# A change to a kernel

A Trainium2 kernel in Tile. Each change is traced through the code before it is run; then its result is given, and at the end why.

## The inputs

The reference program's inputs, by name, type and shape:

~~~text
x: float32 [2, 1024, 256]
cond_2048: float32 [2, 512]
cond_1024: float32 [2, 256]
mask_BxS_ik0: int32 [2, 1024]
mask_BxS_ff1: float32 [2, 1024]
L0_cond_ln_g: float32 [256]
L0_cond_ln_b: float32 [256]
L0_cond_ada_w: float32 [768, 512]
L0_cond_ada_b: float32 [768]
L0_cond_in_proj_w: float32 [1024, 256]
L0_cond_conv_w: float32 [512, 4]
L0_cond_conv_b: float32 [512]
L0_cond_x_proj_w: float32 [96, 512]
L0_cond_dt_proj_w: float32 [512, 64]
L0_cond_dt_proj_b: float32 [512]
L0_cond_A_log: float32 [512, 16]
L0_cond_D_param: float32 [512]
L0_cond_out_proj_w: float32 [256, 512]
L1_cond_norm1_g: float32 [256]
L1_cond_norm1_b: float32 [256]
L1_cond_norm2_g: float32 [256]
L1_cond_norm2_b: float32 [256]
L1_cond_Wx: float32 [512, 256]
L1_cond_bx: float32 [512]
L1_cond_Wz: float32 [512, 256]
L1_cond_bz: float32 [512]
L1_cond_Wf: float32 [256, 512]
L1_cond_bf: float32 [256]
L1_cond_Wada: float32 [768, 512]
L1_cond_bada: float32 [768]
L1_cond_Wc1: float32 [512, 512]
L1_cond_bc1: float32 [512]
L1_cond_Wc2: float32 [512, 512]
L1_cond_bc2: float32 [512]
L1_cond_Wdbc1: float32 [96, 512]
L1_cond_Wdt1: float32 [512, 64]
L1_cond_bdt1: float32 [512]
L1_cond_Alog1: float32 [512, 16]
L1_cond_Dp1: float32 [512]
L1_cond_Wdbc2: float32 [96, 512]
L1_cond_Wdt2: float32 [512, 64]
L1_cond_bdt2: float32 [512]
L1_cond_Alog2: float32 [512, 16]
L1_cond_Dp2: float32 [512]
L2_cond_norm_scale: float32 [256]
L2_cond_norm_bias: float32 [256]
L2_cond_Wq: float32 [256, 256]
L2_cond_bq: float32 [256]
L2_cond_Wk: float32 [256, 256]
L2_cond_bk: float32 [256]
L2_cond_Wv: float32 [256, 256]
L2_cond_bv: float32 [256]
L2_cond_film_emb_W: float32 [512, 512]
L2_cond_film_emb_b: float32 [512]
L2_cond_film_norm_scale: float32 [256]
L2_cond_film_norm_bias: float32 [256]
L2_cond_film_out_W: float32 [256, 256]
L2_cond_film_out_b: float32 [256]
L3_cond_norm_w: float32 [256]
L3_cond_norm_b: float32 [256]
L3_cond_q_w: float32 [256, 256]
L3_cond_q_b: float32 [256]
L3_cond_k_w: float32 [256, 256]
L3_cond_k_b: float32 [256]
L3_cond_v_w: float32 [256, 256]
L3_cond_v_b: float32 [256]
L3_cond_emb_w: float32 [512, 512]
L3_cond_emb_b: float32 [512]
L3_cond_sb_norm_w: float32 [256]
L3_cond_sb_norm_b: float32 [256]
L3_cond_out_w: float32 [256, 256]
L3_cond_out_b: float32 [256]
~~~

## The kernel

This version passes the check below. Parts that the changes do not touch are left out, as marked.

~~~python
from contextlib import ExitStack
import concourse.bass as bass
import concourse.tile as tile
from concourse import mybir
from concourse._compat import with_exitstack
from concourse.bass import ts
from concourse.bass_utils import run_bass_kernel_spmd
from concourse.masks import make_identity
F32 = mybir.dt.float32
I32 = mybir.dt.int32
AF = mybir.ActivationFunctionType
ALU = mybir.AluOpType
AX = mybir.AxisListType
B, T, D, DI, N, R = 2, 1024, 256, 512, 16, 64
H, DH = 16, 16
P = 128
NT = T // P
NS, DS = 4, 32
# ... lines 19 to 25 stand in the diff
for _name, _n in (
    ("ln_g0", 2), ("ln_b0", 2), ("ada_b0", 4), ("conv_w", 16), ("conv_b", 4),
    ("dt_b0", 4), ("D0", 4), ("Alog0", 64),
    ("n2g", 2), ("n2b", 2), ("bx", 4), ("bz", 4), ("bc1", 4), ("bc2", 4),
    ("dt_b1", 4), ("dt_b2", 4), ("D1", 4), ("D2", 4), ("Alog1", 64), ("Alog2", 64),
    ("ng2", 2), ("nb2", 2), ("bk2", 2), ("bv2", 2), ("emb_b2", 4), ("fg2", 2), ("fb2", 2),
    ("ng3", 2), ("nb3", 2), ("bq3", 4), ("bk3", 4), ("emb_b3", 4), ("fg3", 2), ("fb3", 2),
# ... lines 33 to 36 left out
_ROWS = {n: i for i, n in enumerate(("bf1", "bq2", "bo2", "bv3", "bo3"))}
@with_exitstack
def kernel_body(ctx: ExitStack, tc: tile.TileContext, a: dict, out: bass.AP):
    nc = tc.nc
    const = ctx.enter_context(tc.tile_pool(name="const", bufs=1))
    wp = ctx.enter_context(tc.tile_pool(name="wp", bufs=1))
    act = ctx.enter_context(tc.tile_pool(name="act", bufs=15))
    hbp = ctx.enter_context(tc.tile_pool(name="hbp", bufs=8))
    small = ctx.enter_context(tc.tile_pool(name="small", bufs=2))
    dram = ctx.enter_context(tc.tile_pool(name="dram", bufs=1, space=bass.MemoryType.DRAM))
    home = [act]
    def abuf(shape=(P, T), dtype=F32, pool=None):
        return (pool or home[0]).tile(list(shape), dtype, tag="act", name="act_t")
    psum = []
    def wide():
        return psum[-1].tile([P, T], F32, tag="dA", name="dA_t", bufs=2)
    def bank(tag=None):
        tag = tag or mode["bank"]
        return psum[-1].tile([P, 512], F32, tag=tag, name=f"{tag}_t", bufs=banks[tag])
    banks = {"bank": 2, "ys": 2, "av": 1, "sc": 6}
    mode = {"bank": "bank", "part": False, "least": 640}
    def hb():
        return hbp.tile([P, T], F32, tag="hb", name="hb_t")
    def dbuf(shape, name):
        return dram.tile(list(shape), F32, tag=name, name=name)
    work = [0]
    def mm(o, w, x, **kw):
        work[0] += x.shape[-1]
        nc.tensor.matmul(o, w, x, **kw)
# ... lines 66 to 71 stand in the diff
    nc.sync.dma_start(cT, a["condT"])
    mcol_i = const.tile([P, B * NT], I32, tag="mcol_i", name="mcol_i")
    nc.sync.dma_start(mcol_i, a["mask_i_cols"])
    ident = const.tile([P, P], F32, tag="ident", name="ident")
    make_identity(nc, ident)
# ... lines 77 to 84 left out
    blk3 = blk.rearrange("p (j i) -> p j i", i=DH)
    nc.gpsimd.affine_select(
        out=blk3, in_=blk3, compare_op=ALU.is_ge, fill=0.0, base=0,
        pattern=[[-DH, 8], [0, DH]], channel_multiplier=1,
# ... lines 89 to 94 left out
    nc.vector.tensor_reduce(fold, ident.rearrange("p (c n) -> p c n", n=NS), AX.X, ALU.add)
    keep = const.tile([P, B * NT], F32, tag="keep", name="keep")
    nc.vector.tensor_scalar(keep, mcol_i, 1.0, None, ALU.not_equal)
    def col(name, i=0, n=1):
        at, size = _COLS[name]
        assert i + n <= size
        return cols[:, at + i : at + i + n]
    def row(name):
        t = small.tile([P, D], F32, tag="row", name="row", bufs=1)
        nc.sync.dma_start(t, a["rows"][0, ts(_ROWS[name], D)].partition_broadcast(P))
        return t
    negA = []
    for i in range(3):
        t = const.tile([P, 64], F32, tag=f"negA{i}", name=f"negA{i}")
        nc.scalar.activation(t, col(f"Alog{i}", 0, 64), AF.Exp)
        nc.vector.tensor_scalar_mul(t, t, -1.0)
# ... lines 111 to 116 stand in the diff
        tiles = []
        for k in range(4):
            t = abuf((P, width))
            nc.sync.dma_start(t, a[name][ts(k, P), :width])
            tiles.append(t)
        return tiles
    def cond_cols(w, bias, n, aff):
        o = const.tile([P, n, B], F32, tag=f"cc_{bias}", name=f"cc_{bias}")
        ps = bank()
        for c in range(n):
            for k in range(4):
                mm(
                    ps[:, c * B : (c + 1) * B], w[k][:, ts(c, P)], sc[:, k, :],
# ... lines 130 to 132 left out
        nc.vector.tensor_tensor(
            o, ps[:, : n * B].rearrange("p (c b) -> p c b", b=B),
# ... lines 135 to 139 left out
        ps = bank()
# ... lines 141 to 162 left out
    cond = {"gate1": [], "s1": [], "o1": []}
    def cond_first():
        w = load_k("ada_w0", 2 * D)
        for _ in cond_cols(w, "ada_b0", 4, (2, 0, "ln_g0", "ln_b0", "aff0")):
# ... lines 167 to 181 left out
    def cond_later():
# ... lines 183 to 190 left out
        for b in range(B):
# ... lines 192 to 194 left out
            yield from cond_rows(w, scb, brow, 2 * D, b, f"gate1_{b}", cond["gate1"])
            o, s = made
            t = small_t((P, 2, D), "t2", 1)[:, 0, :]
            nc.gpsimd.tensor_scalar(s, s, 1.0, None, ALU.add)
            nc.gpsimd.tensor_tensor(t, s, g1[:, 1, :], ALU.mult)
            nc.gpsimd.tensor_tensor(o, o, t, ALU.add)
            nc.gpsimd.tensor_tensor(s, s, g1[:, 0, :], ALU.mult)
            cond["s1"].append(s)
            cond["o1"].append(o)
            yield
    def cond_last():
        for i in (2, 3):
            w = load_k(f"emb_w{i}", 2 * D)
            yield 4 * T
            yield from cond_cols(
# ... lines 210 to 227 stand in the diff
    def pipe(*pairs):
        last = None
        for make, use in pairs:
            if last is not None:
                last[0](last[1])
                if mode["part"]:
                    yield
            last = (use, make())
            yield
        last[0](last[1])
        yield
    def stats(src, mv):
        for j in range(4):
            st = small_t((P, 6), "st", 4)
            nc.vector.bn_stats(st, src[:, j, :])
            nc.vector.bn_aggr(mv[:, j, :], st)
    def root(mv):
        r = small_t((P, mv.shape[1]), "rstd", 4)
        nc.scalar.activation(r, mv[:, :, 1], AF.Ln, bias=eps)
        nc.scalar.activation(r, r, AF.Exp, scale=-0.5)
# ... lines 248 to 256 left out
    def scaled(src, r, q):
        o = abuf((P, 4, D))
        for j in range(4):
            nc.scalar.activation(
                o[:, j, :], src[:, j, :], AF.Identity,
                bias=q[:, j : j + 1], scale=r[:, j : j + 1],
# ... lines 263 to 276 left out
    def silu(t):
        nc.scalar.activation(t, t, AF.Silu)
        nc.scalar.preload_act_table_set("natural_log_exp_and_others")
    def channels(src, dst, func, scale, bias, halves=(0, 1)):
        def turn(i, c):
            ps = bank()
            for j in range(4):
                flip(ps[:, ts(j, P)], src[halves.index(i)][:, j, ts(c, P)])
            return ps
        def take(i, c, ps):
            nc.scalar.activation(
                dst[c][:, ts(i, 512)], ps, AF.Identity, bias=bias(c), scale=scale(c)
            )
        yield from pipe(*(
            (lambda i=i, c=c: turn(i, c), lambda ps, i=i, c=c: take(i, c, ps))
            for i in halves for c in range(2)
        ))
        if func is AF.Silu:
            done = slice(512 * halves[0], 512 * halves[-1] + 512)
# ... lines 296 to 303 stand in the diff
                ps, w[k // 2][:, k % 2, ts(m, P)], src[k][:, ts(ch, 512)],
                start=(k == 0), stop=(k == n - 1),
            )
        return ps
    def projected(w, src, func, bias, res, keep=True, to=None, count=None):
        def take(m, ch, ps):
            if ch == 0:
                res.append(abuf())
            kw = {} if bias is None else {"bias": bias(m)}
            nc.scalar.activation(res[-1][:, ts(ch, 512)], ps, AF.Identity, **kw)
        def leave(m):
# ... lines 315 to 325 stand in the diff
            take(m, 0, ps)
            ps = project(w, src, m, 1)
            yield
            take(m, 1, ps)
            if m < 3:
                ps = project(w, src, m + 1, 0)
            if func is AF.Silu:
# ... lines 333 to 335 left out
    def by_position(w, src, t2, bias=None):
        ps = bank().rearrange("p (t d) -> p t d", t=2)
        n = len(src)
        for i in range(2):
            for k in range(n):
                mm(
                    ps[:, i, :], src[k][:, ts(2 * t2 + i, P)], w[:, k, :],
                    start=(k == 0), stop=(bias is None and k == n - 1),
                )
            if bias is not None:
                mm(ps[:, i, :], ones, bias[0:1, :], start=False, stop=True)
        return ps
    def twice(v, n=2):
        return v.unsqueeze(1).to_broadcast([P, n, D])
    def diag(v, name=None, out=None):
        t = small_t((P, P), name) if out is None else out
        nc.scalar.activation(t, ident, AF.Identity, scale=v)
        return t
    def ssm_inputs(key, u, w_xp, w_dt, dt_b, st):
        dbl = abuf((R + 2 * N, T))
        def low(ch):
            ps = bank()
            for k in range(4):
                mm(
                    ps[: R + 2 * N, :], w_xp[:, k, :], u[k][:, ts(ch, 512)],
                    start=(k == 0), stop=(k == 3),
                )
# ... lines 363 to 373 stand in the diff
            mm(ps, w_dt[:, ts(d, P)], dbl[:R, ts(ch, 512)], start=True, stop=True)
            return ps
        def parts(d, ch, ps, dt, dtu):
            nc.scalar.activation(dt[:, ts(ch, 512)], ps, AF.Abs, bias=col(dt_b, d))
            nc.scalar.activation(dtu[:, ts(ch, 512)], ps, AF.Relu, bias=col(dt_b, d))
        ps = high(0, 0)
        yield
        for d in range(4):
            dt, dtu = abuf(), abuf()
            parts(d, 0, ps, dt, dtu)
            ps = high(d, 1)
            yield
            parts(d, 1, ps, dt, dtu)
            yield
            nc.scalar.activation(dt, dt, AF.Exp, scale=-1.0)
            nc.scalar.activation(dt, dt, AF.Ln, bias=one)
            if d < 3:
# ... lines 391 to 410 stand in the diff
            o, xn, AF.Identity, lambda c: s0[:, c, b : b + 1], lambda c: o0[:, c, b : b + 1]
        )
        w_xp, w_dt = weight("xp_w0", 4, R + 2 * N), weight64("dt_w0")
# ... lines 414 to 420 stand in the diff
            def conv(ch):
                ps = bank()
                for j in range(4):
                    lag = j if ch == 0 else 0
                    mm(
# ... lines 426 to 429 left out
            def shifted(ch, ps):
                nc.scalar.activation(t[:, ts(ch, 512)], ps, AF.Identity, bias=col("conv_b", m))
            yield from pipe(
                (lambda: project(w_in[:1], xn, m, 0), lambda ps: nc.scalar.copy(xin[:, :512], ps)),
                (lambda: project(w_in[:1], xn, m, 1), lambda ps: nc.scalar.copy(xin[:, 512:], ps)),
                (lambda: conv(0), lambda ps: shifted(0, ps)),
# ... lines 436 to 442 stand in the diff
            w_in[1:], xn, AF.Silu, None, [], False, st["g"], st["gates"]
        )
    def layer1(b, x0, st1, st2):
        mz = []
        xn = []
# ... lines 448 to 454 stand in the diff
                wz, mz, AF.Identity, lambda m: col(f"bc{i}", m), z, True, st["u"]
            )
            yield from ssm_inputs(f"{i}{b}", z, w_xp, w_dt, f"dt_b{i}", st)
# ... lines 458 to 469 stand in the diff
                nc.vector.tensor_tensor(v, v, twice(cond["s1"][b], 4), ALU.mult)
                nc.gpsimd.tensor_tensor(v, v, twice(cond["o1"][b], 4), ALU.add)
                yield
            o = []
            yield from normed(skip, o)
# ... lines 475 to 481 stand in the diff
                o, xn, AF.Identity, lambda c: col("n2g", c), lambda c: col("n2b", c)
            )
            yield from projected(
                w_z, xn, AF.Identity, lambda m: col("bz", m), mz
            )
            wz1 = way(1)
            st2["g"] = dbuf((DI, T), f"g1{b}")
            yield from projected(
                w_x, xn, AF.Silu, lambda m: col("bx", m), [], False, st2["g"], st2["gates"]
            )
            wz2.append(way(2))
            yield from one_way(1, st1, wz1)
        def second():
# ... lines 495 to 516 stand in the diff
    class Behind:
        def __init__(self):
            self.queue = []
            self.soon = []
            self.credit = 0
        def add(self, *steps):
            self.queue.extend(steps)
        def first(self, steps, slots):
            self.soon.append([slots, steps])
        def step(self):
            while self.queue:
                at = work[0]
                try:
                    least = next(self.queue[0])
                    return max(work[0] - at, least or mode["least"])
                except StopIteration:
# ... lines 533 to 538 stand in the diff
                    self.soon.remove(v)
                    self.queue.insert(0, v[1])
            self.credit = min(self.credit + columns, 2 * T)
            while self.queue and self.credit > 0:
# ... lines 543 to 548 stand in the diff
                self.step()
    behind = Behind()
    class Scan:
        def __init__(self, key, nA, Dp, rev, gate, add=None):
            self.st = {"key": key, "have": [], "gates": []}
            self.nA, self.Dp, self.rev, self.gate, self.add = nA, Dp, rev, gate, add
            self.bc = [[None] * NK, [None] * NK]
            self.sp, self.ys, self.rest = {}, {}, {}
        def load_bc(self, k):
            for w in range(2):
                t = bcp.tile([P, T], F32, tag="bc", name="bc")
                at = w * N + k * NS
                nc.sync.dma_start(
                    t,
                    self.st["bc"][at : at + NS, :].unsqueeze(0).to_broadcast([DS, NS, T]),
                )
                self.bc[w][k] = t
# ... lines 566 to 583 left out
        def halves(self, dram_t, d, cp):
# ... lines 585 to 592 left out
        def decay(self, c, k):
            dA = wide()
            at = c * NK + k
# ... lines 596 to 601 left out
        def tile(self, c, k, dA, e):
            far = k % 2 == 1 and c % 2 == 0
# ... lines 604 to 625 left out
        def fold(self, d, cp, k, es):
            for ch in range(2):
                for j, e in enumerate(es):
                    at = 64 * ch + DS * j
                    nc.tensor.matmul(
                        self.ys[d, cp][at : at + DS, :], fold, e[:, ts(ch, 512)],
                        start=False, stop=(k == NK - 1),
                    )
        def finish(self, d, cp):
            t = yp.tile([P, 512], F32, tag="y", name="y")
            if self.gate:
                nc.vector.tensor_tensor(t, self.ys[d, cp], self.rest[d]["g"], ALU.mult)
            else:
                nc.scalar.copy(t, self.ys[d, cp])
# ... lines 640 to 647 stand in the diff
        ]
        made = {"decay": {}, "inputs": {}}
        def ahead(n, kind):
            if n < 2 * len(pairs):
                i, d, cp, k = pairs[n // 2]
                made[kind][n] = getattr(scans[i], kind)(4 * d + 2 * cp + n % 2, k)
        def fold(p):
            i, d, cp, k = pairs[p]
            if k == 0:
                scans[i].begin(d, cp)
            scans[i].fold(d, cp, k, [made["inputs"].pop(2 * p + j) for j in range(2)])
        def following(p):
            q = p - pairs[p][3] + NK
            if q < len(pairs):
                i, d, cp, _ = pairs[q]
                return scans[i], 4 * d + 2 * cp
        s = scans[0]
        behind.until(lambda: s.st["have"])
# ... lines 666 to 673 left out
        ahead(0, "decay")
        ahead(0, "inputs")
        ahead(1, "inputs")
        ahead(2, "inputs")
        for p, (i, d, cp, k) in enumerate(pairs):
# ... lines 679 to 684 stand in the diff
            if k == 2 and cp == 1:
                if d < 3:
                    s.load_rest(d + 1)
                elif nxt:
                    nxt[0].load_rest(0)
            ahead(2 * p + 3, "inputs")
            ahead(2 * p + 1, "decay")
            behind.slot(rates[i])
# ... lines 693 to 695 left out
            if ended and not scans[ended[0]].gate:
                scans[ended[0]].finish(*ended[1:])
            s.tile(4 * d + 2 * cp, k, made["decay"].pop(2 * p), made["inputs"][2 * p])
            if ended:
                if scans[ended[0]].gate:
                    scans[ended[0]].finish(*ended[1:])
                if ended[0] < i:
                    after[i - 1]()
            if k == 3:
                s.load_gate(d, cp)
# ... lines 706 to 709 left out
            if k == 1 and nxt:
                nxt[0].load_spread(nxt[1] + 1, 1)
            behind.slot(rates[i])
            s.tile(4 * d + 2 * cp + 1, k, made["decay"].pop(2 * p + 1), made["inputs"][2 * p + 1])
            if final and i + 1 < len(scans):
# ... lines 715 to 723 stand in the diff
        hT = [abuf() for _ in range(2)]
        yield from channels(
# ... lines 726 to 738 stand in the diff
        xn.extend(abuf() for _ in range(2))
        yield from channels(o, xn, AF.Identity, lambda c: col(g, c), lambda c: col(bias, c))
    def layer2(b, src, dst):
        while not ready[b]:
            yield 2 * T
        w_qk, w_vo = [weight("w2", 2, 2 * D, 2 * i * D) for i in range(2)]
        w_k = [w_qk[:, :, D:]]
        xn = []
        yield from normed_channels(src, "ng2", "nb2", xn)
        mneg_i, mneg = abuf((P, T), I32), abuf()
        nc.sync.dma_start(mneg_i, a["mask_i"][b].partition_broadcast(P))
        yield 2 * T
        nc.vector.tensor_scalar(mneg, mneg_i, 1.0, NEG, ALU.is_equal, ALU.mult)
        kp = [abuf((P, 4, D)) for _ in range(2)]
        for c in range(2):
            kT = abuf()
            def masked(ch, ps):
                nc.vector.scalar_tensor_tensor(
                    kT[:, ts(ch, 512)], ps, col("bk2", c), mneg[:, ts(ch, 512)],
                    ALU.add, ALU.add,
                )
            yield from pipe(*(
                (lambda ch=ch: project(w_k, xn, c, ch), lambda ps, ch=ch: masked(ch, ps))
                for ch in range(2)
            ))
            mx = small_t((P, 1), "kmx")
            nc.vector.tensor_reduce(mx, kT, AX.X, ALU.max, negate=True)
            yield
            sm = small_t((P, 1), "ksm")
# ... lines 768 to 792 left out
        yield from pipe(*(
            (lambda t2=t2: by_position(w_vo[:, :, 0:D], xn, t2),
             lambda ps, t2=t2: kept(t2, ps))
# ... lines 796 to 800 left out
        for t2 in range(NT // 2):
# ... lines 802 to 826 left out
        at = small.tile([P, 2, P], F32, tag="at", name="at", bufs=1)
# ... lines 828 to 843 left out
        def outer(t2):
            ps = bank()
            for i in range(2):
                for c in range(2):
                    mm(
                        ps[:, ts(2 * i + c, P)], qT[c][:, ts(2 * t2 + i, P)], at[:, c, :],
# ... lines 850 to 852 left out
        def divided(t2, ps):
            nc.vector.tensor_tensor(
                y[t2 // 2][:, ts(t2 % 2, 2), :].rearrange("p t (h e) -> p (t h) e", e=DH),
                ps.rearrange("p (h e) -> p h e", e=DH),
                rq[:, ts(t2, 2), :].rearrange("p t h -> p (t h)").unsqueeze(2)
                .to_broadcast([P, 2 * H, DH]),
                ALU.mult,
            )
        yield from pipe(*(
            (lambda t2=t2: outer(t2), lambda ps, t2=t2: divided(t2, ps))
            for t2 in range(NT // 2)
        ))
        yield from stylize(b, y, "aff2", w_vo[:, :, D:], row("bo2"), src, dst)
    def layer3(b, src, st):
        xn = []
        w_q, w_k = [[weight("qk_w3", 2, DI, at)] for at in (0, DI)]
        w_v = weight("vo_w3", 2, D)
        r_bv3 = row("bv3")
        vs = []
        def zeros():
            for _ in range(NT // 2):
                v = abuf((P, 2, H, 32))
                nc.gpsimd.memset(v, 0.0)
                nc.gpsimd.memset(v[:, :, :, DH : DH + 1], 1.0)
                vs.append(v)
        yield from normed_channels(src, "ng3", "nb3", xn, zeros)
        mrow = abuf((4, T))
        nc.sync.dma_start(mrow, a["mask_f"][b].partition_broadcast(4))
        def masked(t2, ps):
            nc.vector.tensor_tensor(ps, ps, twice(r_bv3), ALU.add)
            for i in range(2):
                nc.scalar.activation(
                    vs[t2][:, i, :, 0:DH], ps[:, i, :].rearrange("p (h e) -> p h e", e=DH),
                    AF.Identity, scale=col("mask3", b * NT + 2 * t2 + i),
                )
            st["v"].append(vs[t2])
        yield from pipe(*(
            (lambda t2=t2: by_position(w_v, xn, t2),
             lambda ps, t2=t2: masked(t2, ps))
            for t2 in range(NT // 2)
        ))
        nc.vector.tensor_scalar(mrow, mrow, 1.0, 1e6, ALU.subtract, ALU.mult)
        for g in range(4):
            qa, ka = [abuf(pool=act if b else None) for _ in range(2)]
            def put(o, ch, bias, ps):
                nc.scalar.activation(o[:, ts(ch, 512)], ps, AF.Identity, bias=bias)
            yield from pipe(
                *((lambda ch=ch: project(w_q, xn, g, ch),
                   lambda ps, ch=ch: put(qa, ch, col("bq3", g), ps)) for ch in range(2)),
# ... lines 902 to 909 stand in the diff
        y = [abuf((P, 4, D))]
        def turn(t):
            ps = bank()
            for g in range(4):
                flip(ps[:, ts(g, P)], st["y"][g][:, ts(t, P)])
            return ps
        def divide(t, ps):
            pv = ps.rearrange("p (h e) -> p h e", e=32)
            rs = small_t((P, H, 1), "rs")
            nc.vector.reciprocal(rs, pv[:, :, DH : DH + 1])
            nc.vector.tensor_tensor(
                y[0][:, t % 4, :].rearrange("p (h e) -> p h e", e=DH),
                pv[:, :, 0:DH], rs.to_broadcast([P, H, DH]), ALU.mult,
            )
        yield from pipe(*(
# ... lines 925 to 928 left out
    def attention(sts, done):
        groups = [(b, g) for b in range(B) for g in range(4)]
        mx, mh = {}, {}
        def qk(n):
# ... lines 933 to 935 left out
        def score(n, step, j, top):
            qa, ka = qk(n)
            r = slice(32 * j, 32 * j + 32)
            at, wide_at = divmod(step, 2) if top else divmod(step, NT)[::-1]
# ... lines 940 to 950 left out
        def maxima(n, half):
# ... lines 952 to 961 left out
            qa = qk(n)[0]
# ... lines 963 to 968 left out
        def sums(part, n, step, es):
# ... lines 970 to 973 left out
            for j in range(4):
                at = (j % 2) * 512 + part * 256
# ... lines 976 to 986 left out
        for n in range(-1, len(groups)):
# ... lines 988 to 990 left out
            for step in range(2 * NT):
# ... lines 992 to 998 left out
                for part in range(2):
# ... lines 1000 to 1018 left out
                    if late is not None:
                        sums(part, *late)
                        if part == 1 and late[0] % 4 == 3 and late[1] == NT - 1:
                            done(late[0] // 4, 0)
                        if part == 1:
                            late = None
                    behind.slot(rate)
                if has_e:
                    late = (n, step, es)
                if step == 2:
                    half1 = None
            if has_m:
                half1 = maxima(n + 1, 1)
            if n in (3, 7):
                for part in range(2):
                    sums(part, *late)
# ... lines 1035 to 1042 stand in the diff
    sts = [{"v": [], "qk": [], "y": []} for _ in range(B)]
    with ExitStack() as s:
        bcp, spread, fin, yp = [
            s.enter_context(tc.tile_pool(name=n, bufs=k))
            for n, k in (("bcp", 8), ("spread", 3), ("fin", 1), ("yp", 2))
        ]
        psum.append(s.enter_context(tc.tile_pool(name="psS", bufs=1, space=bass.MemoryType.PSUM)))
        s00 = Scan("00", negA[0], "D0", False, True)
        s01 = Scan("01", negA[0], "D0", False, True)
        s10 = Scan("10", negA[1], "D1", False, False)
        s20 = Scan("20", negA[2], "D2", True, True, s10)
        s11 = Scan("11", negA[1], "D1", False, False)
        s21 = Scan("21", negA[2], "D2", True, True, s11)
# ... lines 1056 to 1082 stand in the diff
        behind.add(
            cond_first(), p01, cond_later(), p10, p20, cond_last(), p11, p21,
            layer2(0, x2[0], x3[0]), layer3(0, x3[0], sts[0]),
        )
# ... lines 1087 to 1109 stand in the diff
    f = {k: np.asarray(v) for k, v in i.items()}
    def cols(v):
        return v.reshape(-1, P).T
    def cols2(v):
        return v.reshape(-1, P, v.shape[1]).transpose(1, 0, 2).reshape(P, -1)
    def states(v):
        o = v.reshape(DI // DS, DS, NK, NS).transpose(1, 3, 0, 2)
        return o.reshape(P, -1)
    def heads(v, const_at=None):
        o = np.zeros((*v.shape[:-1], H, 32), v.dtype)
        o[..., :DH] = v.reshape(*v.shape[:-1], H, DH)
        if const_at is not None:
# ... lines 1122 to 1187 left out
~~~

## The check

Each version is built for the chip and then run in the instruction-level simulator with its race detector on. The run must end, and the outputs must be finite and agree with the reference within bounds. A version can fail by a data race, a semaphore race, a deadlock, NaN or inf, wrong values, a read of memory that it has not written, or a refusal by the build. The simulator fills memory that was never written with NaN and refuses most reads of bytes that still belong to an earlier tile. Tile gives a tile its slot at its first write; tiles of one tag take their slots in the order in which the code first writes them, while other ready work may be reordered; a deadlock over slots is found when the kernel is built.

## Change 1, to the kernel above

~~~diff
--- before.py
+++ after.py
@@ -19,7 +19,7 @@
 NK = N // NS
 EPS = 1e-5
 NEG = -1e30
-RATES = (1350, 1550, 1150, 1050, 1150, 1150)
+RATES = (1350, 1500, 1150, 1050, 1250, 1250)
 RATES3 = (640, 400)
 _COLS = {}
 _NCOLS = 0
@@ -66,6 +66,20 @@
     def flip(o, x):
         work[0] += P // 2
         nc.tensor.transpose(o, x, ident)
+    delayed = []
+    def later(slots, what):
+        if mode["part"]:
+            what()
+        else:
+            delayed.append([slots, what])
+    def flush(slots=None):
+        for v in list(delayed):
+            v[0] -= 1
+            if slots is None or v[0] <= 0:
+                delayed.remove(v)
+                v[1]()
+    def save(slots, to, t):
+        later(slots, lambda: nc.sync.dma_start(to, t))
     cols = const.tile([P, _NCOLS], F32, tag="cols", name="cols")
     nc.sync.dma_start(cols, a["cols"])
     cT = const.tile([P, 4, B], F32, tag="cT", name="cT")
@@ -111,6 +125,7 @@
         negA.append(t)
     sc = const.tile([P, 4, B], F32, tag="sc", name="sc")
     nc.scalar.activation(sc, cT, AF.Silu)
+    nc.scalar.preload_act_table_set("natural_log_exp_and_others")
     def small_t(shape, tag, bufs=2):
         return small.tile(list(shape), F32, tag=tag, name=tag, bufs=bufs)
     def load_k(name, width):
@@ -210,18 +225,23 @@
                 w, f"emb_b{i}", 4, (0, 2, f"fg{i}", f"fb{i}", f"aff{i}")
             )
             yield
-    def weight(name, k, width, at=0, k0=0):
+    def weight(name, k, width, at=0, k0=0, slots=0):
         t = wp.tile(
             [P, k, width], F32, tag=f"w{k * width}", name=f"w_{name}",
             bufs=4 if k * width == 1024 else 1,
         )
-        nc.sync.dma_start(
-            t, a[name].rearrange("(k p) m -> p k m", p=P)[:, k0 : k0 + k, at : at + width]
-        )
+        src = a[name].rearrange("(k p) m -> p k m", p=P)[:, k0 : k0 + k, at : at + width]
+        if slots:
+            save(slots, t, src)
+        else:
+            nc.sync.dma_start(t, src)
         return t
-    def weight64(name):
+    def weight64(name, slots=0):
         t = wp.tile([R, DI], F32, tag="dt", name=f"w_{name}")
-        nc.sync.dma_start(t, a[name])
+        if slots:
+            save(slots, t, a[name])
+        else:
+            nc.sync.dma_start(t, a[name])
         return t
     def positions(src, i):
         return src[ts(i, 512), :].rearrange("(t p) d -> p t d", p=P)
@@ -296,8 +316,8 @@
             nc.scalar.activation(dst[0][:, done], dst[0][:, done], func)
             silu(dst[1][:, done])
             yield
-    def project(w, src, m, ch):
-        ps = bank()
+    def project(w, src, m, ch, ps=None):
+        ps = bank() if ps is None else ps
         n = len(src)
         for k in range(n):
             mm(
@@ -315,11 +335,11 @@
             if func is AF.Silu:
                 silu(res[-1])
             if to is not None:
-                nc.sync.dma_start(to[ts(m, P), :], res[-1])
+                save(2, to[ts(m, P), :], res[-1])
             if not keep:
                 res.pop()
             if count is not None:
-                count.append(m)
+                later(2, lambda: count.append(m))
         ps = project(w, src, 0, 0)
         yield
         for m in range(4):
@@ -363,11 +383,22 @@
             return ps
         def take(ch, ps):
             nc.scalar.copy(dbl[:, ts(ch, 512)], ps[: R + 2 * N, :])
-        yield from pipe(*(
-            (lambda ch=ch: low(ch), lambda ps, ch=ch: take(ch, ps)) for ch in range(2)
-        ))
+        if key == "00":
+            pss = [bank() for _ in range(2)]
+            for k in range(4):
+                for ch in range(2):
+                    mm(
+                        pss[ch][: R + 2 * N, :], w_xp[:, k, :], u[k][:, ts(ch, 512)],
+                        start=(k == 0), stop=(k == 3),
+                    )
+            for ch in range(2):
+                take(ch, pss[ch])
+        else:
+            yield from pipe(*(
+                (lambda ch=ch: low(ch), lambda ps, ch=ch: take(ch, ps)) for ch in range(2)
+            ))
         st["bc"] = dbuf((2 * N, T), f"bc_{key}")
-        nc.sync.dma_start(st["bc"], dbl[R : R + 2 * N, :])
+        save(2, st["bc"], dbl[R : R + 2 * N, :])
         st["dt"] = dbuf((2, DI, T), f"dt_{key}")
         def high(d, ch):
             ps = bank()
@@ -391,20 +422,23 @@
                 ps = high(d + 1, 0)
             yield
             nc.gpsimd.tensor_tensor(dt, dt, dtu, ALU.add)
-            nc.sync.dma_start(st["dt"][0, ts(d, P), :], dt)
+            save(3, st["dt"][0, ts(d, P), :], dt)
             if key != "00":
                 yield
             nc.gpsimd.tensor_tensor(dtu, dt, u[d], ALU.mult)
-            nc.sync.dma_start(st["dt"][1, ts(d, P), :], dtu)
-            st["have"].append(d)
+            save(3, st["dt"][1, ts(d, P), :], dtu)
+            later(3, lambda d=d: st["have"].append(d))
     def layer0(b, st):
         xt = [abuf((P, 4, D)) for _ in range(2)]
         for i in range(2):
             nc.sync.dma_start(xt[i], positions(a["x"][b], i))
-        w_in = [weight("in_w", 2, DI, i * DI) for i in range(2)]
+        if b:
+            w_in = [weight("in_w", 2, DI, i * DI) for i in range(2)]
         yield
         o = []
         yield from normed(xt, o)
+        if not b:
+            w_in = [weight("in_w", 2, DI, i * DI) for i in range(2)]
         xn = [abuf() for _ in range(2)]
         s0, o0 = cond["aff0"]
         yield from channels(
@@ -414,7 +448,25 @@
         u = []
         st["u"] = dbuf((DI, T), f"u0{b}")
         st["g"] = dbuf((DI, T), f"g0{b}")
-        for m in range(4):
+        for m in range(4 if b == 0 else 0):
+            ps, t = wide(), abuf()
+            for ch in range(2):
+                project(w_in[:1], xn, m, ch, ps[:, ts(ch, 512)])
+            nc.scalar.activation(
+                t, ps, AF.Identity, bias=col("conv_b", m), scale=col("conv_w", 4 * m + 3)
+            )
+            for j in range(1, 4):
+                nc.vector.scalar_tensor_tensor(
+                    t[:, j:], ps[:, : T - j], col("conv_w", 4 * m + 3 - j), t[:, j:],
+                    ALU.mult, ALU.add,
+                )
+            nc.scalar.activation(t, t, AF.Silu)
+            save(2, st["u"][ts(m, P), :], t)
+            u.append(t)
+            yield
+        if b == 0:
+            nc.scalar.preload_act_table_set("natural_log_exp_and_others")
+        for m in range(4 if b else 0):
             dgs = abuf((P, 4, P))
             dg = [diag(col("conv_w", 4 * m + j), out=dgs[:, j, :]) for j in range(4)]
             xin, t = abuf(), abuf()
@@ -436,7 +488,7 @@
                 (lambda: conv(1), lambda ps: shifted(1, ps)),
             )
             silu(t)
-            nc.sync.dma_start(st["u"][ts(m, P), :], t)
+            save(2, st["u"][ts(m, P), :], t)
             u.append(t)
         yield from ssm_inputs(f"0{b}", u, w_xp, w_dt, "dt_b0", st)
         yield from projected(
@@ -448,7 +500,7 @@
         def way(i):
             return [weight(f"c{i}_w", 2, DI, 0, k) for k in (0, 2)]
         def one_way(i, st, wz):
-            w_xp, w_dt = weight(f"xp_w{i}", 4, R + 2 * N), weight64(f"dt_w{i}")
+            w_xp, w_dt = weight(f"xp_w{i}", 4, R + 2 * N, slots=2), weight64(f"dt_w{i}", 2)
             st["u"] = dbuf((DI, T), f"u{i}{b}")
             z = []
             yield from projected(
@@ -458,12 +510,9 @@
         def first():
             while not written[b]:
                 yield 2 * T
-            xt = [abuf((P, 4, D)) for _ in range(2)]
-            for i in range(2):
-                nc.sync.dma_start(xt[i], positions(x0, i))
+            xt = yield from halves_of(x0)
             w_z, w_x = [[weight("xz_w", 2, DI, at)] for at in (DI, 0)]
             st1["x"] = dbuf((T, D), f"x1{b}")
-            yield 4 * T
             skip = []
             yield from normed(xt, skip)
             for v in skip:
@@ -475,7 +524,7 @@
             for i, v in enumerate(skip):
                 nc.gpsimd.tensor_tensor(v, v, twice(cond["gate1"][b], 4), ALU.mult)
                 nc.gpsimd.tensor_tensor(xt[i], xt[i], v, ALU.add)
-                nc.sync.dma_start(positions(st1["x"], i), xt[i])
+                save(3, positions(st1["x"], i), xt[i])
                 yield
             xn.extend(abuf() for _ in range(2))
             yield from channels(
@@ -495,22 +544,22 @@
             yield from one_way(2, st2, wz2[0])
         wz2 = []
         return first(), second()
-    def residual(y, w, bias, src, dst, t2s=range(NT // 2)):
+    def load_src(src, bias, halves=(0, 1)):
         far = bias is not None and mode["part"]
-        def part(v, t2):
-            return v[ts(t2, 2 * P), :].rearrange("(t p) d -> p t d", p=P)
-        def make(t2):
-            xr = small_t((P, 2, D), "xr")
-            nc.sync.dma_start(xr, part(src, t2))
+        xt = [abuf((P, 4, D)) for _ in halves]
+        for i, t in zip(halves, xt):
+            nc.sync.dma_start(t, positions(src, i))
             if far:
-                nc.gpsimd.tensor_tensor(xr, xr, twice(bias), ALU.add)
-            return xr, by_position(w, y, t2, None if far else bias)
-        def use(t2, v):
-            xr, ps = v
+                nc.gpsimd.tensor_tensor(t, t, twice(bias, 4), ALU.add)
+        return xt, None if far else bias
+    def residual(y, w, xt, bias, dst, t2s=range(NT // 2)):
+        def use(t2, ps):
+            xr = xt[(t2 - t2s[0]) // 2][:, ts(t2 % 2, 2), :]
             nc.vector.tensor_tensor(xr, xr, ps, ALU.add)
-            nc.sync.dma_start(part(dst, t2), xr)
+            save(2, dst[ts(t2, 2 * P), :].rearrange("(t p) d -> p t d", p=P), xr)
         return pipe(*(
-            (lambda t2=t2: make(t2), lambda v, t2=t2: use(t2, v)) for t2 in t2s
+            (lambda t2=t2: by_position(w, y, t2, bias), lambda ps, t2=t2: use(t2, ps))
+            for t2 in t2s
         ))
     x0 = [dbuf((T, D), f"x0{b}") for b in range(B)]
     written, ready = [False] * B, [False] * B
@@ -533,6 +582,7 @@
                     self.queue.pop(0)
             return 0
         def slot(self, columns):
+            flush(1)
             for v in list(self.soon):
                 v[0] -= 1
                 if v[0] <= 0:
@@ -543,6 +593,9 @@
                 self.credit -= self.step()
         def until(self, done):
             while not done():
+                if delayed:
+                    flush()
+                    continue
                 while self.soon:
                     self.queue.insert(0, self.soon.pop(0)[1])
                 assert self.queue
@@ -640,8 +693,8 @@
             if "y" not in self.st:
                 self.st["y"] = dbuf((DI, T), f"y_{self.st['key']}")
             for ch, dst in enumerate(self.halves(self.st["y"], d, cp)):
-                nc.sync.dma_start(dst, t[ts(ch, 64), :])
-    def chain(scans, rates, after):
+                save(1, dst, t[ts(ch, 64), :])
+    def chain(scans, rates, early, after):
         pairs = [
             (i, d, cp, k)
             for i in range(len(scans)) for d in range(4) for cp in range(2) for k in range(NK)
@@ -679,6 +732,8 @@
             s = scans[i]
             nxt = following(p)
             final = d == 3 and cp == 1
+            if d == 3 and cp == 0 and k == 0:
+                early[i]()
             if k == 0 and nxt:
                 for w in range(2):
                     nxt[0].load_spread(nxt[1], w)
@@ -715,9 +770,10 @@
                 scans[i + 1].load_bc(k)
         fold(len(pairs) - 1)
         scans[-1].finish(3, 1)
-        after[-1]()
+        flush()
     def stylize(b, y, aff, w_o, bias, src, dst, halves=(0, 1)):
         s, o = cond[aff]
+        xt, bias = load_src(src, bias, halves)
         yn = []
         yield from normed(y, yn)
         y.clear()
@@ -726,13 +782,22 @@
             yn, hT, AF.Silu, lambda c: s[:, c, b : b + 1], lambda c: o[:, c, b : b + 1], halves
         )
         yield from residual(
-            hT, w_o, bias, src, dst, range(2 * halves[0], 2 * halves[-1] + 2)
+            hT, w_o, xt, bias, dst, range(2 * halves[0], 2 * halves[-1] + 2)
         )
+    def halves_of(src):
+        xt = [abuf((P, 4, D)) for _ in range(2)]
+        there = []
+        def load():
+            for i in range(2):
+                nc.sync.dma_start(xt[i], positions(src, i))
+            there.append(1)
+        later(2, load)
+        while not there:
+            yield 2 * T
+        yield 2 * T
+        return xt
     def normed_channels(src, g, bias, xn, then=lambda: None):
-        xb = [abuf((P, 4, D)) for _ in range(2)]
-        for i in range(2):
-            nc.sync.dma_start(xb[i], positions(src, i))
-        yield 4 * T
+        xb = yield from halves_of(src)
         o = []
         yield from normed(xb, o)
         then()
@@ -902,8 +967,8 @@
                 *((lambda ch=ch: project(w_k, xn, g, ch),
                    lambda ps, ch=ch: put(ka, ch, col("bk3", g), ps)) for ch in range(2)),
             )
-            nc.sync.dma_start(ka[DH + 1 :: 32, :], mrow)
-            st["qk"].append((qa, ka))
+            save(2, ka[DH + 1 :: 32, :], mrow)
+            later(2, lambda v=(qa, ka): st["qk"].append(v))
             yield
     def last(b, st, src, i):
         w_o = weight("vo_w3", 2, D, D)
@@ -1035,8 +1100,8 @@
                 late = None
                 done(n // 4, 1)
         mode.update(bank="sc", part=False)
-        while behind.queue:
-            behind.step()
+        while behind.queue or behind.soon:
+            behind.slot(2 * T)
     x2 = [dbuf((T, D), f"x2{b}") for b in range(B)]
     x3 = [dbuf((T, D), f"x3{b}") for b in range(B)]
     ctx.enter_context(tc.manual_schedule())
@@ -1056,27 +1121,38 @@
         p00, p01 = layer0(0, s00.st), layer0(1, s01.st)
         p10, p20 = layer1(0, x0[0], s10.st, s20.st)
         p11, p21 = layer1(1, x0[1], s11.st, s21.st)
-        def gathered(st, w, gate):
-            y = [abuf() for _ in range(4)]
-            for d in range(4):
-                nc.sync.dma_start(y[d], st["y"][ts(d, P), :])
-            nc.gpsimd.tensor_tensor(w, w, twice(gate, 4), ALU.mult)
-            return y
-        def out0(b, st):
-            w = weight("out_w0", 4, D)
-            y = gathered(st, w, cond["gate0"][b])
-            def steps():
-                yield from residual(y, w, None, a["x"][b], x0[b])
-                written[b] = True
-            return steps()
-        def out1(b, st, x1):
-            w, bias = weight("f_w", 4, D), row("bf1")
-            y = gathered(st, w, cond["gate1"][b])
-            nc.gpsimd.tensor_tensor(bias, bias, cond["gate1"][b], ALU.mult)
-            def steps():
-                yield from residual(y, w, bias, x1, x2[b])
-                ready[b] = True
-            return steps()
+        class Closing:
+            def __init__(self, name, gate, b, st, src, dst, done, bias=None):
+                self.name, self.gate, self.b, self.st = name, gate, b, st
+                self.src, self.dst, self.done, self.bias = src, dst, done, bias
+            def early(self):
+                gate = cond[self.gate][self.b]
+                self.w = weight(self.name, 4, D)
+                self.row = self.bias and row(self.bias)
+                nc.gpsimd.tensor_tensor(self.w, self.w, twice(gate, 4), ALU.mult)
+                if self.bias:
+                    nc.gpsimd.tensor_tensor(self.row, self.row, gate, ALU.mult)
+            def after(self):
+                y = [abuf() for _ in range(4)]
+                res = []
+                def load():
+                    res.extend(load_src(self.src(), self.row))
+                    for d in range(4):
+                        nc.sync.dma_start(y[d], self.st["y"][ts(d, P), :])
+                def steps():
+                    while not res:
+                        yield 2 * T
+                    yield from residual(y, self.w, *res, self.dst)
+                    later(3, lambda: self.done.__setitem__(self.b, True))
+                later(3, load)
+                behind.first(steps(), 6)
+        outs = [
+            Closing("out_w0", "gate0", b, s0.st, lambda b=b: a["x"][b], x0[b], written)
+            for b, s0 in enumerate((s00, s01))
+        ] + [
+            Closing("f_w", "gate1", b, s2.st, lambda s1=s1: s1.st["x"], x2[b], ready, "bf1")
+            for b, (s1, s2) in enumerate(((s10, s20), (s11, s21)))
+        ]
         behind.add(p00)
         for _ in range(7):
             behind.step()
@@ -1087,23 +1163,20 @@
         chain(
             [s00, s01, s10, s20, s11, s21],
             RATES,
-            [
-                lambda: behind.first(out0(0, s00.st), 3),
-                lambda: behind.first(out0(1, s01.st), 3),
-                lambda: None,
-                lambda: behind.first(out1(0, s20.st, s10.st["x"]), 3),
-                lambda: None,
-                lambda: None,
-            ],
+            *zip(*(
+                (o.early, o.after) if o else (lambda: None, lambda: None)
+                for o in (outs[0], outs[1], None, outs[2], None, outs[3])
+            )),
         )
         behind.until(lambda: len(sts[0]["qk"]) == 4)
     home[0] = ctx.enter_context(tc.tile_pool(name="act2", bufs=17))
     psum.append(ctx.enter_context(tc.tile_pool(name="psA", bufs=1, space=bass.MemoryType.PSUM)))
     banks["bank"] = 1
     mode.update(part=True, least=320)
+    outs[3].after()
     def done(b, half):
         behind.add(last(b, sts[b], x3[b], half))
-    behind.add(out1(1, s21.st, s11.st["x"]), layer2(1, x2[1], x3[1]), layer3(1, x3[1], sts[1]))
+    behind.add(layer2(1, x2[1], x3[1]), layer3(1, x3[1], sts[1]))
     attention(sts, done)
 def _layout(i):
     import numpy as np
~~~

### Trace

1. Hunks in order.
 - `RATES`: scans 1, 4 and 5 change.
 - New `delayed`, `later`, `flush`, `save`: DMAs and flags are postponed by a count of slots unless `mode["part"]`.
 - One more table preload after `sc`.
 - `weight`, `weight64` gain `slots` (wp tags `w384`, `dt`).
 - `project` can take a PSUM tile.
 - `projected`: save and `count` delayed by 2.
 - `ssm_inputs`: for key 00 two open banks; saves of bc and dt delayed by 2 and 3, `have` by 3.
 - `layer0`: b=0 convolves from `wide()` (tag dA) on VectorE; `w_in` moves.
 - `layer1`: delayed weights, `halves_of`, delayed x1 save.
 - `residual` and `load_src`: act tiles replace the small tag `xr`; the save is delayed by 2.
 - `Behind.slot` and `until` flush.
 - `chain`: `early`, and a final `flush()` in place of `after[-1]()`.
 - `stylize`, `halves_of`, `normed_channels`, layer3's mask row.
 - The tail loop of `attention` uses `slot`.
 - `Closing` replaces `out0`, `out1`.

2. Queue mechanics. `save(2, ...)` appends [2, what]. Only `flush` removes it. `slot` calls `flush(1)`, which lowers every count and runs an entry at 0 or below. `save(2)` made during slot s therefore has count 1 after slot s+1's flush and is issued in slot s+2. Bare `flush()` issues everything. In part mode `later` runs at once.

3. The convolution for b=0. `wide()` is [128,1024] fp32, 4 KiB, two banks, and `project` writes 512 columns per matmul, one bank each. ScalarE writes `t` with tap 3, then VectorE adds `ps[:, : T - j]` times tap 3-j into `t[:, j:]`, for j = 1 to 3. For j=1, t[1] receives x[0], a causal lag. Each VectorE instruction has one PSUM tensor input and one SBUF tensor, which the Trainium skill allows (at most one tensor input from PSUM). dA is used by these four tiles before `behind.until(lambda: s.st["have"])` lets `decay` start.

4. Key 00 banks. Two accumulation groups are open together, but `pss` holds two `bank()` tiles and `banks["bank"]` is 2, so each has its own bank. One start cannot clear the other's bits.

5. Can `have` be seen before its data? The dt and dtu saves have count 3 and enter the list before `later(3, ...)`; bc and u entered earlier with count 2. `flush` walks `list(delayed)` in order, so the flag is set after the DMAs are issued in the code, and Tile orders the DRAM reads after them. The same holds for x0: save 2, then `written` at 3.

6. Delayed weights in `one_way`. `w_xp` is put off by 2 slots; its reader comes after `projected`, four m of two 2048-column projects. A slot's credit is at most 2048, so more than 2 slots pass. In `until`, the list is flushed before every step. The write precedes the read.

7. Slots of tag act (15). In `ssm_inputs` of layer1: mz 4, z 4, dbl 1, and dt/dtu. At 640 columns per step and four steps per d, d takes about 1.7 to 2.4 slots, and a save stays pending 3, so three pairs can live: 4+4+1+6 = 15. That fits alone. `Closing` adds 4+2, at slot 8 of a later scan; whether both coincide depends on credit and on the left-out yields of `normed`. No total can be formed.

8. Tag w1024 (4 bufs). `early` takes one at d=3, cp=0, k=0, 16 slots before the scan's end. In scan 1 the other user is p10, whose wz1 and wz2 hold all four while `one_way(1)` projects. Is that finished by slot 48? About 63k columns are granted after slot 6, less about 13k for closing 0 and its wait; p10 needs something near 55k to 60k. The count rests on unseen yields. This is a possible deadlock, not established.

9. Tag row (1 buf). `outs[3].early` takes it in scan 5 until after the chain, while layer3(0) also uses `row("bv3")`. It must be finished by slot 48 of scan 5; the raised 1250 rates point that way, with an estimate of some 80k columns against about 110k. Probably clear.

10. Chain end. `flush()` issues the y saves of scan 5, and `outs[3].after()` is called after `mode.update(part=True, least=320)`, so its `load` runs at once and after those saves. In that mode `load_src` folds the bias into `xt` and returns None. Consistent.

11. `residual` indices: with halves (1,), t2s = 2, 3; `(t2 - 2) // 2` is 0 and `ts(t2 % 2, 2)` gives rows 0-1 and 2-3. Right.

12. The end of the kernel. At n=7 `done(n // 4, 1)` queues `last(1, ...)`, and then `mode.update(bank="sc", part=False)` runs before the loop. So that generator's saves are delayed again. `last`'s call to `stylize` is among left-out lines, but `stylize` is the printed path that takes `src` and `halves`, and `last` receives `src, i` as its counterparts; its `residual` ends in `save(2, dst[...], xr)`.

13. Run it. `pipe` for t2 = 2, 3 without part: make(2), yield; use(2) [save A], make(3), yield; use(3) [save B], yield; end. Use(3) adds no matmul columns, so that step costs `least` = 320. If credit remains, the next `step` meets StopIteration in the same slot s, pops and returns 0, and the loop `while behind.queue or behind.soon` ends: B has count 2. If credit is spent, slot s+1 flushes once (B has count 1), the generator ends, and the loop ends. B needs the flush of slot s+2, which never comes.

14. Does anything close it? The loop tests `queue` and `soon`, not `delayed`. `attention` ends there; after `attention(sts, done)` comes `def _layout(i)`. The only bare `flush()` calls are in `until` and at the chain's end, both earlier. So B, rows 768 to 1023 of batch 1 in `out`, is never issued in the program; A may be lost too.

15. Result. The build sees no illegal operand from this: the missing DMA is simply absent. The output rows stay at the fill of unwritten memory, NaN, and the finite check fails. The lost store is certain on every schedule if `last` writes through `stylize`; slot deadlocks (steps 7 to 9) would be met earlier but are only possible. Forecast: NaN in the output.

Verdict before the run: it produces NaN or inf (chance of passing: 8 in 100).

### Result

The version deadlocked.

~~~text
DeadlockException: Deadlock detected!
Tile w_out_w0_2369 (needed by I-2370, InstDMACopy from kernel.py::237) is waiting for a slot of tag 'w1024' of pool 'wp' (bufs=4); all of that tag's slots are held by w_c1_w_2227, w_c1_w_2229, w_c2_w_2355, w_c2_w_2357.
Tile dA_t_2438 (needed by I-2439, InstActivation from kernel.py::649) is waiting for a slot of tag 'dA' of pool 'psS' (bufs=2); all of that tag's slots are held by dA_t_2404, dA_t_2421.
If the tiles on a line above must be live at the same time, raise bufs= for their tag or give some of them another tag.
  line 1257, in kernel: with tile.TileContext(nc) as tc:
~~~

## Trying a fix

Step 8 found it: `early` asks for `w_out_w0_2369`, the fifth w1024 tile, while `w_c1_w_2227`, `w_c1_w_2229`, `w_c2_w_2355` and `w_c2_w_2357` fill bufs=4. `dA_t_2438` likely waits behind it. A fifth buffer, room for step 7's closing tiles and step 14's stores are needed.

~~~diff
--- before.py
+++ after.py
@@ -229,5 +229,5 @@
         t = wp.tile(
             [P, k, width], F32, tag=f"w{k * width}", name=f"w_{name}",
-            bufs=4 if k * width == 1024 else 1,
+            bufs=5 if k * width == 1024 else 1,
         )
         src = a[name].rearrange("(k p) m -> p k m", p=P)[:, k0 : k0 + k, at : at + width]
@@ -501,4 +501,5 @@
             return [weight(f"c{i}_w", 2, DI, 0, k) for k in (0, 2)]
         def one_way(i, st, wz):
+            mode["way"] = i
             w_xp, w_dt = weight(f"xp_w{i}", 4, R + 2 * N, slots=2), weight64(f"dt_w{i}", 2)
             st["u"] = dbuf((DI, T), f"u{i}{b}")
@@ -1101,5 +1102,5 @@
                 done(n // 4, 1)
         mode.update(bank="sc", part=False)
-        while behind.queue or behind.soon:
+        while behind.queue or behind.soon or delayed:
             behind.slot(2 * T)
     x2 = [dbuf((T, D), f"x2{b}") for b in range(B)]
@@ -1134,4 +1135,5 @@
                     nc.gpsimd.tensor_tensor(self.row, self.row, gate, ALU.mult)
             def after(self):
+                behind.until(lambda: mode.get("way") != 1)
                 y = [abuf() for _ in range(4)]
                 res = []
~~~

Five buffers hold the four `c1_w` and `c2_w` tiles and one closing weight; their 4 KiB likely equals what the removed `xr` tag gave up. Finishing the first way before a closing keeps act near 4 + 2 + 2 + 6 = 14 of 15. The tail loop now drains `delayed`. Left-out tiles, the row tag and later act peaks remain risks, so a pass is about even. Chance of passing: 52 in 100.

The patched version passed the check.

The run confirms that the patched version builds and passes, in the simulator and not on a chip. It cures the slot deadlock. It gives up the space of one more w1024 buffer, and, where the first way is unfinished when a closing starts, the pacing of its remaining steps by the scan's slots. The `until` call and the `delayed` test were not run alone, so neither is proven needed. The fifth buffer alone adds 4 KiB per partition, and `xr` in `residual` had two buffers of 2 KiB; whether left-out lines still use that tag is not shown. The sum 4 + 2 + 2 + 6 rests on left-out lines, and no run checked it. A tag of its own for the closing weight might also do.

## Why change 1 failed

Tiles of one tag are first written in code order, and a fifth needs one of the four to be read for the last time first. Here the remaining reads belong to steps that come later in the code than the blocked load. Before the change `out0` loaded its weight from `after`, past the scan's end, which gave `one_way(1)` those slots to finish.

The second fault, in the tail of `attention`, rests on another rule: a loop that drains postponed work must test the list that holds it, or that list must be flushed after the loop. No run showed its outcome. Before the change the stores were issued at once.

On a chip. The build stops while the instructions are being ordered, so no program exists and nothing reaches a chip.

The trace in hindsight. Step 8 named the tag, the four holders and the moment, then stopped at "This is a possible deadlock, not established." Its own numbers leaned further: 63k columns, less 13k, leave about 50k against a need of 55k to 60k. The shortfall was not drawn. Nor was the effect of blocking followed: `weight` issues on `nc.sync`, probably ahead of the scan's later loads, so a full tag can stop the scan as well.

Step 15 rightly said that a slot deadlock would be met earlier, but it ranked the lost store as certain and the deadlock as merely possible, and so forecast NaN. The lost store of steps 12 to 14 follows from the printed code if `last` stores through `stylize`. The deadlock stopped the build before it could show, and the patched version drains `delayed` in that loop.

To carry over. When a change moves a tile's first write earlier, or the last reads of other tiles of its tag later, count the tiles of its tag still to be read at that point in code order; if they fill `bufs`, check whether their remaining reads depend on work queued behind the blocked write.
